# A change to a kernel

A Trainium2 kernel in Tile for eight cores. Each change is traced through the code before it is run; then its result is given, and at the end why.

## The inputs

From the reference program:

~~~python
kernel_name = 'mk_decoder_postln_d1_seqx_r8_cc8c5e'
~~~

The reference program's inputs, by name, type and shape, before any split over the cores:

~~~text
x: bfloat16 [32, 64, 256]
ctx_2048: bfloat16 [32, 64, 256]
L0_attn_w_project: bfloat16 [768, 256]
L0_attn_w_out: bfloat16 [256, 256]
L0_xattn_Wq: bfloat16 [64, 64]
L0_xattn_bq: bfloat16 [64]
L0_xattn_Wk: bfloat16 [64, 64]
L0_xattn_bk: bfloat16 [64]
L0_xattn_Wv: bfloat16 [64, 64]
L0_xattn_bv: bfloat16 [64]
L0_xattn_Wo: bfloat16 [64, 64]
L0_xattn_bo: bfloat16 [64]
L0_ffn_w1: bfloat16 [1024, 256]
L0_ffn_b1: bfloat16 [1024]
L0_ffn_ln_g: bfloat16 [1024]
L0_ffn_ln_b: bfloat16 [1024]
L0_ffn_w2: bfloat16 [256, 1024]
L0_ffn_b2: bfloat16 [256]
~~~

## The kernel

This version passes the check below.

~~~python
import math
import numpy as np
import ml_dtypes
import concourse.bass as bass
import concourse.tile as tile
from concourse import mybir
F32 = mybir.dt.float32
BF = mybir.dt.bfloat16
F16 = mybir.dt.float16
ACT = mybir.ActivationFunctionType
ALU = mybir.AluOpType
AX = mybir.AxisListType
EPS = 1e-5
MAGIC = 1536.0
WMAGIC = 192.0
SH = ("core_a", "core_b", "hbm")
def input_shard_spec():
    return {"x": (SH, None, None), "ctx_2048": (SH, None, None)}
def _consts():
    a = np.zeros((128, 192), np.float32)
    a[:, 0:128] = np.eye(128)
    k = np.arange(128) % 64
    a[:, 128:192] = np.where(k[:, None] > np.arange(64)[None, :], -1e9, 0.0)
    c = np.zeros((128, 512), np.float32)
    kc = 8
    inv = 1.0 / 10000.0 ** (np.arange(0, kc, 2, dtype=np.float32) / kc)
    f = np.arange(256, dtype=np.float32)[:, None] * inv[None, :].astype(np.float32)
    pos = np.concatenate([f, f], axis=-1)
    cos, sin = np.cos(pos).T, np.sin(pos).T
    c[:, 0:256] = np.tile(np.concatenate([cos, sin, cos, sin]), (4, 1))
    c[:, 256:512] = np.tile(np.concatenate([cos, cos, sin, sin]), (4, 1))
    R = np.zeros((8, 8), np.float32)
    for i in range(4):
        R[i, i + 4] = -1.0
        R[i + 4, i] = 1.0
    I8 = np.eye(8, dtype=np.float32)
    e = np.zeros((64, 640), np.float32)
    for h in range(8):
        for blk, (mq, mk) in enumerate([(I8, I8), (R, I8), (I8, R), (R, R)]):
            e[8 * h:8 * h + 8, 32 * h + 8 * blk:32 * h + 8 * blk + 8] = mq.T
            e[8 * h:8 * h + 8, 256 + 32 * h + 8 * blk:256 + 32 * h + 8 * blk + 8] = mk.T
    e[:, 512:576] = np.eye(64)
    e[:, 576:640] = np.eye(64)
    return [v.astype(ml_dtypes.bfloat16) for v in (a, c, e)]
def _constf():
    c = np.zeros((128, 4), np.float32)
    par = (np.arange(128) // 16) % 2
    c[:, 0] = par == 0
    c[:, 1] = par == 1
    c[:, 2] = -0.5
    return c
FLOOR = 1e-5 * math.sqrt(EPS)
def kernel(tc, ins, outs):
    nc = tc.nc
    out = outs[0][:, :, :]
    ins = {k: v[tuple(slice(None) for _ in v.shape)] for k, v in ins.items()}
    V, S, G, PE = nc.vector, nc.scalar, nc.gpsimd, nc.tensor
    ca, cc_, ce = _consts()
    ca_d = nc.inline_tensor(ca, name="kconst_a")
    cc_d = nc.inline_tensor(cc_, name="kconst_c")
    ce_d = nc.inline_tensor(ce, name="kconst_e")
    cf_d = nc.inline_tensor(_constf(), name="kconst_f")
    with tc.sbuf_pool(name="wp", bufs=1) as wp, \
         tc.sbuf_pool(name="work", bufs=2) as wk:
        def sb(name, shape, dt=BF):
            return wp.tile(shape, dt, name=name)
        ring = [0]
        def psS(dt=F32, n=1024, k=None):
            if k is None:
                k = ring[0] % 3
                ring[0] += 1
            return pools[0].tile([128, n], dt, name="psS%d" % k, tag="S%d" % k, bufs=1)
        def psm(shape, dt=F32, tag="M"):
            return pools[0].tile(shape, dt, name="ps" + tag, tag=tag, bufs=1)
        pools = [None]
        xs = sb("xs", [128, 2, 256])
        wpj = sb("wpj", [128, 6, 256])
        wou = sb("wou", [128, 2, 256])
        ca = sb("ca", [128, 192])
        ct = sb("ct", [128, 512])
        ce = sb("ce", [64, 640])
        cf = sb("cf", [128, 4], F32)
        cx = sb("cx", [128, 2, 256])
        wq = sb("wq", [64, 4, 64])
        bi = sb("bi", [64, 4])
        w1 = sb("w1", [128, 8, 256])
        w2 = sb("w2", [128, 2, 1024])
        b1z = sb("b1z", [128, 1024])
        lg = sb("lg", [128, 1024])
        lb = sb("lb", [128, 1024])
        b2 = sb("b2", [128, 256])
        SP = nc.sync
        wpv = ins["L0_attn_w_project"].rearrange("(c p) d -> p c d", p=128)
        SP.dma_start(out=ca[:], in_=ca_d[:, :])
        S.dma_start(out=wpj[:, 0:4], in_=wpv[:, 0:4])
        SP.dma_start(out=xs[:], in_=ins["x"].flatten_outer_dims().rearrange("(p q) d -> q p d", q=128))
        S.dma_start(out=wpj[:, 4:6], in_=wpv[:, 4:6])
        nc.scalar.preload_act_table_set("natural_log_exp_and_others")
        SP.dma_start(out=cf[:], in_=cf_d[:, :])
        SP.dma_start(out=ce[:], in_=ce_d[:, :])
        SP.dma_start(out=wou[:], in_=ins["L0_attn_w_out"].rearrange("(c p) d -> p c d", p=128))
        SP.dma_start(out=cx[:], in_=ins["ctx_2048"].flatten_outer_dims().rearrange("(p q) d -> q p d", q=128))
        SP.dma_start(out=ct[:], in_=cc_d[:, :])
        SP.dma_start(out=w1[:], in_=ins["L0_ffn_w1"].rearrange("(c p) d -> p c d", p=128))
        SP.dma_start(out=w2[:], in_=ins["L0_ffn_w2"].rearrange("(c p) d -> p c d", p=128))
        for i, n in ((1, "Wk"), (0, "Wq"), (2, "Wv"), (3, "Wo")):
            G.dma_start(out=wq[:, i, :], in_=ins["L0_xattn_" + n])
        with nc.allow_non_contiguous_dma(reason="bias columns"):
            for i, n in ((1, "bk"), (0, "bq"), (2, "bv"), (3, "bo")):
                G.dma_start(out=bi[:, i:i + 1], in_=ins["L0_xattn_" + n].unsqueeze(1))
        ident, maskn = ca[:, 0:128], ca[:, 128:192]
        trq, trk = ct[:, 0:256], ct[:, 256:512]
        eqk = [ce[:, 0:256], ce[:, 256:512]]
        dup64 = ce[:, 512:640]
        mh = cf[:, 2:3]
        vab = sb("vab", [128, 2, 2, 16, 17])
        wxT = sb("wxT", [128, 2, 2, 256])
        wbd = sb("wbd", [128, 2, 128])
        dz = [sb("dz%d" % p, [128, 128]) for p in range(2)]
        vpad = [sb("vpad%d" % p, [128, 2, 2, 1024]) for p in range(2)]
        onesf = sb("onesf", [128, 128], F32)
        wrm = sb("wrm", [128, 512])
        V.memset(wrm[:], 0.0)
        V.memset(vab[:], 0.0)
        for p in range(2):
            V.memset(vab[0:64, p, 0, :, 16:17], 1.0)
            V.memset(vab[64:128, p, 1, :, 16:17], 1.0)
        V.memset(wxT[:], 0.0)
        V.memset(wbd[:], 0.0)
        def vdiag(p, sc, bb, off):
            t = vpad[p][:, sc, bb, :]
            return bass.AP(t.tensor, t.offset + off, [list(t.ap[0]), [136, 8], [1, 8]])
        def vpad_init(p):
            G.memset(vpad[p][:].bitcast(F32), 0.0)
            for sc in range(2):
                for bb in range(2):
                    G.memset(vdiag(p, sc, bb, 64 * (1 - bb)), 1.0)
        vpad_init(0)
        vpad_init(1)
        G.memset(b1z[:].bitcast(F32), 0.0)
        G.memset(onesf[:], 1.0)
        for p in range(2):
            G.memset(dz[p][:], 0.0)
        SP.dma_start(out=b1z[0:1, :], in_=ins["L0_ffn_b1"].unsqueeze(0))
        SP.dma_start(out=lg[:], in_=ins["L0_ffn_ln_g"].partition_broadcast(128))
        SP.dma_start(out=lb[:], in_=ins["L0_ffn_ln_b"].partition_broadcast(128))
        SP.dma_start(out=b2[:], in_=ins["L0_ffn_b2"].partition_broadcast(128))
        xT = [sb("xT%d" % p, [128, 2, 128]) for p in range(2)]
        wpT = sb("wpT", [128, 2, 768])
        woT = sb("woT", [128, 2, 256])
        qT = [[sb("qT%d%d" % (p, e), [128, 2, 128]) for e in range(2)] for p in range(2)]
        kT = [sb("kT%d" % p, [128, 2, 128]) for p in range(2)]
        PT = [sb("PT%d" % p, [128, 4, 4, 64]) for p in range(2)]
        rcs = sb("rcs", [128, 2, 16, 1], F32)
        x1 = [sb("x1_%d" % p, [128, 256]) for p in range(2)]
        sts = {}
        def masks(p):
            sts[p] = [psm([128, 256], tag="B%d" % j) for j in range(4)]
            for j in range(4):
                PE.matmul(sts[p][j][:].rearrange("k (a q) -> k a q", a=4), ident,
                          maskn.unsqueeze(1).to_broadcast([128, 4, 64]), start=True, stop=False, skip_group_check=True)
        def trans4(dst, src):
            for dh in range(2):
                for c in range(2):
                    PE.transpose(dst[:, dh, c * 128:(c + 1) * 128], src[:, c, dh * 128:(dh + 1) * 128], ident)
        def x_trans(p, dst):
            for dh in range(2):
                PE.transpose(dst[:, dh, :], xs[:, p, dh * 128:(dh + 1) * 128], ident)
            V.tensor_copy(xT[p][:], dst)
        def proj(p, o_, b0):
            for c in range(2):
                for dh in range(2):
                    PE.matmul(o_[:, c, :], wpT[:, dh, b0 + c * 128:b0 + (c + 1) * 128], xT[p][:, dh, :], start=dh == 0, stop=dh == 1)
        def proj_v(p, o_):
            for dh in range(2):
                PE.matmul(o_, xT[p][:, dh, :], wpT[:, dh, 512:768], start=dh == 0, stop=dh == 1)
            cp = V.tensor_copy if p == 0 else S.copy
            cp(vab[0:64, p, 0, :, 0:16], o_[0:64].rearrange("q (h c) -> q h c", c=16))
            cp(vab[64:128, p, 1, :, 0:16], o_[64:128].rearrange("q (h c) -> q h c", c=16))
        def scores(p):
            for c in range(2):
                for par in range(2):
                    for bb in range(2):
                        for j in range(4):
                            o = (c * 2 + par) * 64
                            PE.matmul(sts[p][j][64 * bb:64 * bb + 64, o:o + 64],
                                      kT[p][32 * j:32 * j + 32, c, 64 * bb:64 * bb + 64],
                                      qT[p][par][32 * j:32 * j + 32, c, 64 * bb:64 * bb + 64],
                                      start=False, stop=True, skip_group_check=True)
            for j in range(4):
                S.activation(PT[p][:, j].rearrange("k a q -> k (a q)"), sts[p][j][:], ACT.Exp, scale=0.25)
        def layernorm(o, s, nm):
            st6 = wk.tile([128, 6], F32, name=nm + "_st")
            mv = wk.tile([128, 2], F32, name=nm + "_mv")
            ve = wk.tile([128, 1], F32, name=nm + "_ve")
            rs = wk.tile([128, 1], F32, name=nm + "_rs")
            V.bn_stats(st6[:], s)
            V.bn_aggr(mv[:], st6[:])
            V.tensor_scalar(ve[:], mv[:, 1:2], EPS, None, ALU.add)
            G.tensor_tensor(rs[:], ve[:], mh, ALU.pow)
            yield
            V.tensor_scalar(o, s, mv[:, 0:1], rs[:], ALU.subtract, ALU.mult)
            return mv, rs
        def self_tail(p, tags="MMM"):
            o = psm([128, 16, 17], tag=tags[0])
            for h in range(16):
                c, j, par = h // 8, (h % 8) // 2, h % 2
                for bb in range(2):
                    PE.matmul(o[64 * bb:64 * bb + 64, h], PT[p][:, j, c * 2 + par, :], vab[:, p, bb, h], start=True, stop=True)
            yield
            att = wk.tile([128, 16, 16], BF, name="att")
            V.reciprocal(rcs[:, p], o[:, :, 16:17])
            V.tensor_tensor(att[:], o[:, :, 0:16], rcs[:, p].to_broadcast([128, 16, 16]), ALU.mult)
            yield
            af = att[:].rearrange("q h c -> q (h c)")
            t = psm([128, 2, 128], BF, tag=tags[1])
            for dh in range(2):
                PE.transpose(t[:, dh, :], af[:, dh * 128:(dh + 1) * 128], ident)
            aT = wk.tile([128, 2, 128], BF, name="aT")
            V.tensor_copy(aT[:], t[:])
            yield
            t = psm([128, 256], tag=tags[2])
            for dh in range(2):
                PE.matmul(t[:], aT[:, dh, :], woT[:, dh, :], start=dh == 0, stop=dh == 1)
            s1 = wk.tile([128, 256], F32, name="s1")
            V.tensor_tensor(s1[:], t[:], xs[:, p, :], ALU.add)
            yield from layernorm(x1[p][:], s1[:], "ln1")
        bx = sb("bx", [128, 5], F32)
        bvd = sb("bvd", [128, 1])
        KS = [[sb("KS%d%d" % (p, g), [128, 2, 256]) for g in range(2)] for p in range(2)]
        QS = [[sb("QS%d%d" % (p, g), [128, 2, 256]) for g in range(2)] for p in range(2)]
        def cross_wx(i, t):
            for half in range(2):
                PE.matmul(t[64 * half:64 * half + 64, :], wq[:, i, :], eqk[i], start=True, stop=True)
            S.copy(wxT[0:64, i, 0, :], t[0:64, :])
            S.copy(wxT[64:128, i, 1, :], t[64:128, :])
        def cross_wbd(t):
            for i in range(2):
                for half in range(2):
                    PE.matmul(t[64 * half:64 * half + 64, i, :], wq[:, 2 + i, :], ident[0:64, 0:64], start=True, stop=True)
            S.copy(wbd[0:64, :, 0:64], t[0:64])
            S.copy(wbd[64:128, :, 64:128], t[64:128])
        def cross_bias(t):
            for i in range(2):
                for g in range(2):
                    PE.matmul(t[:, 2 * i + g:2 * i + g + 1], eqk[i][:, g * 128:(g + 1) * 128], bi[:, i:i + 1], start=True, stop=True)
            PE.matmul(t[:, 4:5], dup64, bi[:, 2:3], start=True, stop=True)
            S.copy(bx[:, 0:4], t[:, 0:4])
            S.copy(bvd[:], t[:, 4:5])
        def cross_bias_o(t):
            PE.matmul(t[:], wbd[:, 1, :], bvd[:], start=True, stop=False)
            PE.matmul(t[:], dup64, bi[:, 3:4], start=False, stop=True)
            V.tensor_copy(bx[:, 4:5], t[:])
        def rope_mm(t, i, g, src):
            for bb in range(2):
                PE.matmul(t[:, bb, :], wxT[:, i, bb, g * 128:(g + 1) * 128], src, start=True, stop=True)
        def ks_stt(p, g, t):
            V.scalar_tensor_tensor(KS[p][g][:], t, bx[:, 2 + g:3 + g], trk.unsqueeze(1).to_broadcast([128, 2, 256]), ALU.add, ALU.mult)
        def ks_evac(p, g, t):
            kb = wk.tile([128, 2, 256], BF, name="kb")
            S.activation(kb[:], t, ACT.Identity, bias=bx[:, 2 + g:3 + g])
            G.tensor_tensor(KS[p][g][:], kb[:], trk.unsqueeze(1).to_broadcast([128, 2, 256]), ALU.mult)
        def qs_evac(p, g, t, bbs=(0, 1)):
            for bb in bbs:
                V.scalar_tensor_tensor(QS[p][g][:, bb, :], t[:, bb, :], bx[:, g:g + 1], trq, ALU.add, ALU.mult)
        def v_mm(p, t):
            for sc in range(2):
                PE.matmul(t[:, sc].rearrange("p b c -> p (b c)"), cx[:, p, sc * 128:(sc + 1) * 128], wbd[:, 0, :], start=True, stop=True)
        def v_evac(p, t):
            for sc in range(2):
                for bb in range(2):
                    V.tensor_copy(vdiag(p, sc, bb, 64 * bb), t[:, sc, bb, :].rearrange("p (h c) -> p h c", c=8))
        isq = 1.0 / math.sqrt(8.0)
        Lden = sb("Lden", [128, 2, 256], F32)
        on = [sb("on%d" % p, [128, 256]) for p in range(2)]
        x2 = [sb("x2_%d" % p, [128, 256]) for p in range(2)]
        def norm_cols(p, bb, cs, acc):
            hi, lo = slice(64 * bb, 64 * bb + 64), slice(64 - 64 * bb, 128 - 64 * bb)
            r = wk.tile([128, 256], F32, name="rden")
            S.activation(Lden[hi, p, cs], acc[lo, bb, cs], ACT.Ln)
            S.activation(r[hi, cs], Lden[hi, p, cs], ACT.Exp, scale=-1.0)
            V.tensor_tensor(on[p][hi, cs], acc[hi, bb, cs], r[hi, cs], ALU.mult)
        accs = {}
        pend = []
        def flush():
            for p, bb, heads, pt, first, last in pend:
                if first:
                    if bb == 0:
                        accs[p] = psm([128, 2, 256], tag="A")
                acc = accs[p]
                for k, h in enumerate(heads):
                    for sc in range(2):
                        PE.matmul(acc[:, bb, :], vpad[p][:, sc, bb, h * 128:(h + 1) * 128], pt[:, k, sc, :],
                                  start=first and k == 0 and sc == 0, stop=last and k == 1 and sc == 1)
                if last:
                    norms.append((p, bb, slice(0, 256), acc))
            pend.clear()
        norms = []
        def run_norms():
            for a_ in norms:
                norm_cols(*a_)
            norms.clear()
        def batch(p, bb, g, mid=None):
            st = [psS().rearrange("s (j c t) -> s j c t", j=2, c=2) for _ in range(2)]
            for sc in range(2):
                for j in range(4):
                    PE.matmul(st[j // 2][:, j % 2, sc, :], KS[p][g][32 * j:32 * j + 32, bb, sc * 128:(sc + 1) * 128],
                              QS[p][g][32 * j:32 * j + 32, bb, :], start=True, stop=True)
            items = []
            run_norms()
            for u in range(2):
                pt = wk.tile([128, 2, 2, 256], BF, name="pt", bufs=6)
                S.activation(pt[:], st[u][:], ACT.Exp, scale=isq)
                h0 = g * 4 + 2 * u
                items.append((p, bb, (h0, h0 + 1), pt, h0 == 0, h0 == 6))
            if mid:
                mid()
            flush()
            pend.extend(items)
        lnst = {}
        def cross_tail(p):
            t = psm([128, 256])
            PE.matmul(t[:], wbd[:, 1, :], on[p][:], start=True, stop=True)
            s2 = wk.tile([128, 256], F32, name="s2")
            V.scalar_tensor_tensor(s2[:], t[:], bx[:, 4:5], x1[p][:], ALU.add, ALU.add)
            lnst[p] = yield from layernorm(x2[p][:], s2[:], "ln2")
        ws = sb("ws", [128, 8], F32)
        mw = sb("mw", [128, 2], F32)
        iw = sb("iw", [128, 2], F32)
        w1T = sb("w1T", [128, 2, 1024])
        w2T = sb("w2T", [128, 8, 256])
        identh = sb("identh", [128, 128], F16)
        wfl = [w1[:].rearrange("p c d -> p (c d)"), w2[:].rearrange("p c d -> p (c d)")]
        wz = [sb("wz%d" % i, [128, 2048]) for i in range(2)]
        def w_abs(i, ks):
            for k in ks:
                V.tensor_reduce(ws[:, 4 * i + k:4 * i + k + 1], wfl[i][:, k * 512:(k + 1) * 512], AX.X, ALU.add, apply_absolute_value=True)
        def w_scale(i):
            t = psm([128, 4])
            PE.matmul(t[:], onesf[:], ws[:, 4 * i:4 * i + 4], start=True, stop=True)
            wt = wk.tile([128, 1], F32, name="wt")
            V.tensor_reduce(wt[:], t[:], AX.X, ALU.add)
            V.tensor_scalar(mw[:, i:i + 1], wt[:], 1.0 / 262144.0, 1e-5, ALU.mult, ALU.max)
            V.reciprocal(iw[:, i:i + 1], mw[:, i:i + 1])
        wcs = {}
        def w_q1(i, k):
            ks = slice(k * 1024, (k + 1) * 1024)
            wcs[i, k] = wk.tile([128, 1024], BF, name="wc", bufs=2)
            G.tensor_scalar(wcs[i, k][:], wfl[i][:, ks], iw[:, i:i + 1], WMAGIC, ALU.mult, ALU.add)
        def w_q2(i, k):
            ks = slice(k * 1024, (k + 1) * 1024)
            V.tensor_scalar(wz[i][:, ks], wcs[i, k][:], WMAGIC - 1.0, WMAGIC + 1.0, ALU.max, ALU.min)
        def w_trans(i, q, t):
            for c in range(8):
                if i == 0:
                    src = wz[0][:, c * 256 + q * 128:c * 256 + q * 128 + 128]
                else:
                    ic, dd = q * 4 + c // 2, c % 2
                    src = wz[1][:, dd * 1024 + ic * 128:dd * 1024 + ic * 128 + 128]
                PE.transpose(t[:, c * 128:(c + 1) * 128], src, ident)
        def w_evac(i, q, t):
            dst = w1T[:, q, :] if i == 0 else w2T[:, q * 4:(q + 1) * 4, :].rearrange("p c d -> p (c d)")
            V.tensor_scalar(dst, t, WMAGIC, None, ALU.subtract)
        def w1_trans(q):
            t = psm([128, 1024], BF)
            w_trans(0, q, t)
            w_evac(0, q, t[:])
        every = [sb("every0", [128, 8, 258]), sb("every1", [128, 8, 256])]
        mine = [sb("mine0", [128, 258]), sb("mine1", [128, 256])]
        def col(nm):
            return wk.tile([128, 1], F32, name=nm)
        hs = [slice(0, 512), slice(512, 1024)]
        fst = [{}, {}]
        def ffn_quant(p):
            F = fst[p]
            mv, rs = lnst[p]
            ms, rr, am, tq, qs, a, dq, hdq, idq = [col("f%d" % i) for i in range(9)]
            V.tensor_reduce(am[:], x2[p][:], AX.X, ALU.max, apply_absolute_value=True)
            V.tensor_scalar(tq[:], am[:], FLOOR, 1.0 / 127.0, ALU.max, ALU.mult)
            V.reciprocal(qs[:], tq[:])
            xq = wk.tile([128, 256], F16, name="xq")
            V.scalar_tensor_tensor(ms[:], rs[:], mv[:, 1:2], rs[:], ALU.mult, ALU.mult)
            V.tensor_scalar(xq[:], x2[p][:], qs[:], MAGIC, ALU.mult, ALU.add)
            V.tensor_scalar(ms[:], ms[:], EPS, None, ALU.add)
            G.tensor_tensor(rr[:], ms[:], mh, ALU.pow)
            t = psm([128, 2, 128], F16)
            for dh in range(2):
                PE.transpose(t[:, dh, :], xq[:, dh * 128:(dh + 1) * 128], identh[:])
            xqT = wk.tile([128, 2, 128], BF, name="xqT")
            yield
            V.tensor_scalar(xqT[:], t[:], MAGIC, 127.0, ALU.subtract, ALU.min)
            F["xqT"] = xqT
            yield
            V.tensor_scalar(a[:], am[:], rr[:], 1e-5, ALU.mult, ALU.max)
            V.tensor_scalar(dq[:], a[:], mw[:, 0:1], 1.0 / 127.0, ALU.mult, ALU.mult)
            V.reciprocal(idq[:], dq[:])
            V.tensor_scalar(hdq[:], dq[:], 0.5, None, ALU.mult)
            V.tensor_copy(dz[p][:, 0:1], idq[:])
            t = psm([128, 128], BF)
            PE.transpose(t[:], dz[p][:], ident)
            dzT = wk.tile([128, 128], BF, name="dzT")
            yield
            V.tensor_copy(dzT[:], t[:])
            F.update(dzT=dzT, hdq=hdq)
        def ffn_u(p):
            fst[p]["u"] = psS(k=p)
        def warm_on(t, n):
            for _ in range(n):
                PE.matmul(t, wrm[:, 0:128], wrm[:, 0:t.shape[-1]], start=True, stop=True)
        def ffn_mm1a(p):
            F = fst[p]
            for h in hs:
                for dh in range(2):
                    PE.matmul(F["u"][:, h], F["xqT"][:, dh, :], w1T[:, dh, h], start=dh == 0, stop=False)
        def ffn_mm1b(p):
            F = fst[p]
            for h in hs:
                PE.matmul(F["u"][:, h], F["dzT"][:], b1z[:, h], start=False, stop=True)
        def ffn_act(p):
            F = fst[p]
            u, hdq = F["u"], F["hdq"]
            th = wk.tile([128, 1024], F32, name="th")
            sl = wk.tile([128, 1024], F32, name="sl")
            ge = wk.tile([128, 1024], BF, name="ge")
            st = wk.tile([128, 2, 6], F32, name="fst")
            for h in hs:
                S.activation(th[:, h], u[:, h], ACT.Tanh, scale=hdq[:])
            for h in hs:
                yield
                V.scalar_tensor_tensor(sl[:, h], th[:, h], 1.0, u[:, h], ALU.add, ALU.mult)
                S.activation(ge[:, h], sl[:, h], ACT.Gelu, scale=hdq[:])
            for i, h in enumerate(hs):
                yield
                V.bn_stats(st[:, i, :], ge[:, h])
            mv2 = wk.tile([128, 2], F32, name="fmv")
            V.bn_aggr(mv2[:], st[:].rearrange("p a b -> p (a b)"))
            ve, r2, ssq, am2, tq2, qs2, rr2, a2, dq2 = [col("g%d" % i) for i in range(9)]
            V.tensor_scalar(ve[:], mv2[:, 1:2], EPS, None, ALU.add)
            G.tensor_tensor(r2[:], ve[:], mh, ALU.pow)
            x2b = wk.tile([128, 256], BF, name="x2b")
            G.tensor_tensor(x2b[:], x2[p][:], b2[:], ALU.add)
            yield
            z = wk.tile([128, 1024], BF, name="z")
            y = wk.tile([128, 1024], BF, name="y")
            if p == 0:
                nb = col("nb")
                V.tensor_scalar(nb[:], mv2[:, 0:1], r2[:], -1.0, ALU.mult, ALU.mult)
                S.activation(z[:], ge[:], ACT.Identity, scale=r2[:], bias=nb[:])
                yield
                V.tensor_tensor(z[:], z[:], lg[:], ALU.mult)
                V.tensor_tensor(y[:], z[:], lb[:], ALU.add)
            else:
                V.scalar_tensor_tensor(z[:], ge[:], mv2[:, 0:1], lg[:], ALU.subtract, ALU.mult)
                yield
                V.scalar_tensor_tensor(y[:], z[:], r2[:], lb[:], ALU.mult, ALU.add)
            sq = wk.tile([128, 1024], BF, name="sq")
            S.activation(sq[:], y[:], ACT.Square, accum_out=ssq[:])
            yield
            V.tensor_reduce(am2[:], y[:], AX.X, ALU.max, apply_absolute_value=True)
            V.tensor_scalar(tq2[:], am2[:], FLOOR, 1.0 / 127.0, ALU.max, ALU.mult)
            V.reciprocal(qs2[:], tq2[:])
            yq = wk.tile([128, 1024], F16, name="yq")
            yqT = wk.tile([128, 1024], BF, name="yqT")
            o = psm([128, 256], tag="A")
            warm_on(o[:], 10 * p)
            ts = [psS(F16, 512, k=2), psm([128, 512], F16)]
            for i, h in enumerate(hs):
                V.tensor_scalar(yq[:, h], y[:, h], qs2[:], MAGIC, ALU.mult, ALU.add)
                for c in range(4):
                    cc = slice(i * 512 + c * 128, i * 512 + (c + 1) * 128)
                    PE.transpose(ts[i][:, c * 128:(c + 1) * 128], yq[:, cc], identh[:])
            V.tensor_scalar(ssq[:], ssq[:], 1.0 / 1024.0, EPS, ALU.mult, ALU.add)
            G.tensor_tensor(rr2[:], ssq[:], mh, ALU.pow)
            yield
            for i, h in enumerate(hs):
                V.tensor_scalar(yqT[:, h], ts[i][:], MAGIC, 127.0, ALU.subtract, ALU.min)
                for c in range(4 * i, 4 * i + 4):
                    PE.matmul(o[:], yqT[:, c * 128:(c + 1) * 128], w2T[:, c, :], start=c == 0, stop=c == 7)
            V.tensor_scalar(a2[:], am2[:], rr2[:], 1e-5, ALU.mult, ALU.max)
            V.tensor_scalar(dq2[:], a2[:], mw[:, 1:2], 1.0 / 127.0, ALU.mult, ALU.mult)
            yield
            s3 = wk.tile([128, 256], F32, name="s3")
            V.scalar_tensor_tensor(s3[:], o[:], dq2[:], x2b[:], ALU.mult, ALU.add)
            yield from layernorm(mine[p][:, 0:256], s3[:], "ln3")
        def exchange(p):
            with tc.collective(replica_groups=[list(range(8))], shared_outs=[every[p][:]], sems=1) as cc:
                (recv,) = cc.sems
                inc = cc.remote_dma_broadcast_einops(every[p][:], mine[p][:], remote_sem=recv, repeat="R p f -> S p R f")
                cc.wait_inc(recv, inc, acquire=[every[p][:]])
            nc.sync.dma_start(out=out.flatten_outer_dims().rearrange("(r p q) d -> p q r d", r=8, p=2)[p], in_=every[p][:, :, 0:256])
        cnt = sb("cnt", [128, 4], F32)
        okc = sb("okc", [128, 2], F32)
        unsafe = sb("unsafe", [128, 1], mybir.dt.int32)
        def check_ranges():
            lf = Lden[:].rearrange("p a b -> p (a b)")
            rf = rcs[:].rearrange("p a h o -> p (a h o)")
            cj = wk.tile([128, 512], BF, name="cj")
            V.tensor_scalar(cj[:], lf, 60.0, 0.0, ALU.is_le, ALU.add, accum_out=cnt[:, 0:1])
            V.tensor_scalar(cj[:], lf, -60.0, 0.0, ALU.is_ge, ALU.add, accum_out=cnt[:, 1:2])
            V.tensor_scalar(cj[:, 0:32], rf, 1e25, 0.0, ALU.is_le, ALU.add, accum_out=cnt[:, 2:3])
            V.tensor_scalar(cj[:, 0:32], rf, 1e-25, 0.0, ALU.is_ge, ALU.add, accum_out=cnt[:, 3:4])
            V.tensor_reduce(okc[:, 0:1], cnt[:], AX.X, ALU.add)
            V.tensor_scalar(mine[0][:, 256:258], okc[:, 0:1].to_broadcast([128, 2]), 1087.5, None, ALU.is_ge)
        def gather_flag():
            V.tensor_reduce(okc[:, 1:2], every[0][:, :, 256], AX.X, ALU.add)
            t = psm([128, 1], tag="S2")
            PE.matmul(t[:], onesf[:], okc[:, 1:2], start=True, stop=True)
            V.tensor_scalar(unsafe[:], t[:], 1023.5, None, ALU.is_lt)
        def recompute():
            sel = lambda i, n: ident[0:16, i:i + 1].to_broadcast([16, n])
            def neg_max_T(nm):
                t = psm([16, 128], BF, "M")
                PE.transpose(t[:], nm[:], ident)
                nmT = wk.tile([16, 128], BF, name="nmT")
                V.tensor_copy(nmT[:], t[:])
                return nmT
            for p in range(2):
                nm = wk.tile([128, 16], BF, name="nm")
                for j in range(4):
                    t = psm([128, 4, 64], tag="S%d" % (j % 3))
                    for a_ in range(4):
                        for bb in range(2):
                            o = t[64 * bb:64 * bb + 64, a_, :]
                            PE.matmul(o, maskn[0:64, :], ident[0:64, 0:64], start=True, stop=False, skip_group_check=True)
                            PE.matmul(o, qT[p][a_ % 2][32 * j:32 * j + 32, a_ // 2, 64 * bb:64 * bb + 64],
                                      kT[p][32 * j:32 * j + 32, a_ // 2, 64 * bb:64 * bb + 64], start=False, stop=True, skip_group_check=True)
                    V.tensor_reduce(nm[:, 4 * j:4 * j + 4], t[:], AX.X, ALU.max, negate=True)
                nmT = neg_max_T(nm)
                for j in range(4):
                    t = psm([128, 256], tag="S%d" % (j % 3))
                    PE.matmul(t[:].rearrange("k (a q) -> k a q", a=4), ident,
                              maskn.unsqueeze(1).to_broadcast([128, 4, 64]), start=True, stop=False, skip_group_check=True)
                    for a_ in range(4):
                        for bb in range(2):
                            o = t[64 * bb:64 * bb + 64, 64 * a_:64 * a_ + 64]
                            PE.matmul(o, kT[p][32 * j:32 * j + 32, a_ // 2, 64 * bb:64 * bb + 64],
                                      qT[p][a_ % 2][32 * j:32 * j + 32, a_ // 2, 64 * bb:64 * bb + 64], start=False, stop=False, skip_group_check=True)
                            PE.matmul(o, sel(4 * j + a_, 64), nmT[:, 64 * bb:64 * bb + 64], start=False, stop=True, skip_group_check=True)
                    S.activation(PT[p][:, j].rearrange("k a q -> k (a q)"), t[:], ACT.Exp, scale=0.25)
                run(self_tail(p))
                for g in range(2):
                    qa = psm([128, 2, 256])
                    rope_mm(qa, 0, g, x1[p][:])
                    qs_evac(p, g, qa)
                for bb in range(2):
                    nm = wk.tile([128, 16], BF, name="nm")
                    for h in range(8):
                        g, j = h // 4, h % 4
                        t = psm([128, 2, 256], tag="S%d" % (h % 3))
                        for c in range(2):
                            PE.matmul(t[:, c, :], QS[p][g][32 * j:32 * j + 32, bb, c * 128:(c + 1) * 128], KS[p][g][32 * j:32 * j + 32, bb, :],
                                      start=True, stop=True)
                        V.tensor_reduce(nm[:, 2 * h:2 * h + 2], t[:], AX.X, ALU.max, negate=True)
                    nmT = neg_max_T(nm)
                    acc = psm([128, 256], tag="A")
                    for h in range(8):
                        g, j = h // 4, h % 4
                        t = psm([128, 2, 256], tag="S%d" % (h % 3))
                        for sc in range(2):
                            PE.matmul(t[:, sc, :], KS[p][g][32 * j:32 * j + 32, bb, sc * 128:(sc + 1) * 128],
                                      QS[p][g][32 * j:32 * j + 32, bb, :], start=True, stop=False, skip_group_check=True)
                            for c in range(2):
                                PE.matmul(t[:, sc, c * 128:(c + 1) * 128], sel(2 * h + c, 128), nmT[:, :], start=False, stop=True, skip_group_check=True)
                        pt = wk.tile([128, 2, 256], BF, name="ptf")
                        S.activation(pt[:], t[:], ACT.Exp, scale=isq)
                        for sc in range(2):
                            PE.matmul(acc[:], vpad[p][:, sc, bb, h * 128:(h + 1) * 128], pt[:, sc, :],
                                      start=h == 0 and sc == 0, stop=h == 7 and sc == 1)
                    hi, lo = slice(64 * bb, 64 * bb + 64), slice(64 - 64 * bb, 128 - 64 * bb)
                    r = wk.tile([128, 256], F32, name="rden")
                    V.reciprocal(r[hi, :], acc[lo, :])
                    V.tensor_tensor(on[p][hi, :], acc[hi, :], r[hi, :], ALU.mult)
                run(cross_tail(p))
                run(ffn_quant(p))
                ffn_u(p)
                ffn_mm1a(p)
                ffn_mm1b(p)
                run(ffn_act(p))
            for p in range(2):
                exchange(p)
        def run(gen, n=99):
            for _ in range(n):
                if next(gen, "end") == "end":
                    return
        E = mybir.EngineType
        def warm(n, cols=512, tag="B0"):
            wt_ = psm([128, 512], tag=tag)
            for _ in range(n):
                PE.matmul(wt_[:, 0:cols], wrm[:, 0:128], wrm[:, 0:cols], start=True, stop=True)
        with tc.manual_schedule(engines={E.PE, E.Activation, E.DVE, E.Pool}):
          with tc.psum_pool(name="ps1", bufs=1) as ps1:
            pools[0] = ps1
            T2 = [128, 2, 256]
            warm(5)
            masks(0)
            mt = psm([128, 2, 128], BF, "B4")
            x_trans(0, mt[:])
            tq_ = psm(T2, BF, "B5")
            trans4(tq_, wpj[:, 0:2])
            S.copy(wpT[:, :, 0:256], tq_[:])
            tk_ = psm(T2, BF, "B6")
            trans4(tk_, wpj[:, 2:4])
            V.tensor_copy(wpT[:, :, 256:512], tk_[:])
            q0 = psm([128, 2, 128], tag="B4")
            proj(0, q0, 0)
            S.activation(qT[0][0][:], q0[:], ACT.Copy, scale=cf[:, 0:1])
            tv_ = psm(T2, BF, "B7")
            trans4(tv_, wpj[:, 4:6])
            k0 = psm([128, 2, 128], tag="B5")
            proj(0, k0, 256)
            V.tensor_copy(kT[0][:], k0[:])
            V.tensor_scalar(qT[0][1][:], q0[:], cf[:, 1:2], None, ALU.mult)
            S.copy(wpT[:, :, 512:768], tv_[:])
            xt1 = psm([128, 2, 128], BF, "B6")
            x_trans(1, xt1[:])
            scores(0)
            v0 = psm([128, 256], tag="B7")
            proj_v(0, v0[:])
            q1 = psm([128, 2, 128], tag="B4")
            proj(1, q1, 0)
            k1 = psm([128, 2, 128], tag="B5")
            proj(1, k1, 256)
            V.tensor_scalar(qT[1][1][:], q1[:], cf[:, 1:2], None, ALU.mult)
            to_ = psm(T2, BF, "B6")
            trans4(to_, wou)
            st0 = self_tail(0, ("B7", "B4", "B5"))
            run(st0, 1)
            S.activation(qT[1][0][:], q1[:], ACT.Copy, scale=cf[:, 0:1])
            S.copy(woT[:], to_)
            run(st0, 1)
            V.tensor_copy(kT[1][:], k1[:])
            wx = psm([128, 256], tag="B0")
            cross_wx(1, wx[:])
            wx = psm([128, 256], tag="B1")
            cross_wx(0, wx[:])
            bt = psm([128, 2, 64], tag="B2")
            cross_wbd(bt)
            run(st0, 1)
            cbt = psm([128, 5], tag="B3")
            cross_bias(cbt)
            ks0 = psm(T2, tag="B6")
            rope_mm(ks0, 1, 0, cx[:, 0, :])
            run(st0, 1)
            ks_stt(0, 0, ks0[:])
            ks1 = psm(T2, tag="B7")
            rope_mm(ks1, 1, 1, cx[:, 0, :])
            ks_evac(0, 1, ks1[:])
            masks(1)
            vp0 = psm([128, 2, 2, 64], tag="B4")
            v_mm(0, vp0)
            scores(1)
            ks2 = psm(T2, tag="B5")
            rope_mm(ks2, 1, 0, cx[:, 1, :])
            ks_evac(1, 0, ks2[:])
            ks3 = psm(T2, tag="B7")
            rope_mm(ks3, 1, 1, cx[:, 1, :])
            v1t = psm([128, 256], tag="B0")
            proj_v(1, v1t[:])
            ks_evac(1, 1, ks3[:])
            run(st0)
            v_evac(0, vp0)
            qa = psm(T2, tag="B6")
            rope_mm(qa, 0, 0, x1[0][:])
            qb = psm(T2, tag="B5")
            rope_mm(qb, 0, 1, x1[0][:])
            for bb in range(2):
                qs_evac(0, 0, qa, (bb,))
                qs_evac(0, 1, qb, (bb,))
          with tc.psum_pool(name="ps2", bufs=1, reuse_waits="tile") as ps2:
            pools[0] = ps2
            ring[0] = 0
            st1 = self_tail(1)
            batch(0, 0, 0)
            run(st1, 2)
            w_abs(0, (0, 1))
            batch(0, 0, 1, lambda: run(st1, 1))
            vp1 = psm([128, 2, 2, 64])
            v_mm(1, vp1)
            v_evac(1, vp1)
            w_abs(0, (2,))
            batch(0, 1, 0, lambda: run(st1, 1))
            cbo = psm([128, 1])
            cross_bias_o(cbo)
            w_abs(0, (3,))
            run(st1)
            def m3(g):
                qa = psm(T2)
                rope_mm(qa, 0, g, x1[1][:])
                return qa
            qa1 = []
            batch(0, 1, 1, lambda: qa1.append(m3(0)))
            qs_evac(1, 0, qa1[0])
            V.tensor_copy(identh[:], ident)
            batch(1, 0, 0, lambda: qa1.append(m3(1)))
            qs_evac(1, 1, qa1[1])
            w_abs(1, (0, 1))
            w_scale(0)
            w_q1(0, 0)
            w_q1(0, 1)
            ct0 = cross_tail(0)
            batch(1, 0, 1)
            w_abs(1, (2, 3))
            run(ct0, 1)
            w_q2(0, 0)
            batch(1, 1, 0)
            run(ct0)
            w_q2(0, 1)
            w_scale(1)
            w_q1(1, 0)
            w_q1(1, 1)
            fq0 = ffn_quant(0)
            run(fq0, 1)
            batch(1, 1, 1)
            run(fq0, 1)
            w1_trans(0)
            w1_trans(1)
            run(fq0)
            w_q2(1, 0)
            w_q2(1, 1)
            flush()
            run_norms()
            nc.scalar.preload_act_table_set("gelu_and_others")
            ffn_u(0)
            ffn_mm1a(0)
            ffn_mm1b(0)
            fa0 = ffn_act(0)
            fa1 = ffn_act(1)
            ct1 = cross_tail(1)
            run(ct1, 1)
            w2p = psS(BF, 2048, k=2)
            w_trans(1, 0, w2p[:, 0:1024])
            w_trans(1, 1, w2p[:, 1024:2048])
            run(fa0, 1)
            w_evac(1, 0, w2p[:, 0:1024])
            run(ct1)
            ffn_u(1)
            warm_on(fst[1]["u"][:, 0:512], 4)
            fq1 = ffn_quant(1)
            run(fq1, 1)
            run(fa0, 1)
            run(fq1, 1)
            ffn_mm1a(1)
            run(fa0, 1)
            run(fq1, 1)
            w_evac(1, 1, w2p[:, 1024:2048])
            run(fq1)
            ffn_mm1b(1)
            run(fa1, 1)
            check_ranges()
            run(fa0, 2)
            run(fa1, 1)
            run(fa0, 1)
            run(fa1, 1)
            run(fa0, 1)
            run(fa1, 1)
            run(fa0, 1)
            run(fa1, 1)
            run(fa0, 1)
            run(fa1, 1)
            run(fa0, 1)
            run(fa1, 1)
            run(fa0)
            exchange(0)
            gather_flag()
            run(fa1)
            exchange(1)
        rv = nc.values_load(unsafe[0:1, 0:1], min_val=0, max_val=1)
        with tc.If(rv > 0):
            with tc.psum_pool(name="ps3", bufs=1) as ps3:
                pools[0] = ps3
                recompute()
~~~

## The check

Each version is built for the chip and then run in the instruction-level simulator with its race detector on. The run must end, and the outputs must be finite and agree with the reference within bounds. A version can fail by a data race, a semaphore race, a deadlock, NaN or inf, wrong values, a read of memory that it has not written, or a refusal by the build. The simulator fills memory that was never written with NaN and refuses most reads of bytes that still belong to an earlier tile. Tile gives a tile its slot at its first write; tiles of one tag take their slots in the order in which the code first writes them, while other ready work may be reordered; a deadlock over slots is found when the kernel is built.

## Change 1, to the kernel above

~~~diff
--- before.py
+++ after.py
@@ -188,7 +188,7 @@
                                       qT[p][par][32 * j:32 * j + 32, c, 64 * bb:64 * bb + 64],
                                       start=False, stop=True, skip_group_check=True)
             for j in range(4):
-                S.activation(PT[p][:, j].rearrange("k a q -> k (a q)"), sts[p][j][:], ACT.Exp, scale=0.25)
+                S.activation(PT[p][:, j].rearrange("k a q -> k (a q)"), sts[p][j][:], ACT.Exp, scale=0.5)
         def layernorm(o, s, nm):
             st6 = wk.tile([128, 6], F32, name=nm + "_st")
             mv = wk.tile([128, 2], F32, name=nm + "_mv")
@@ -495,7 +495,7 @@
             lf = Lden[:].rearrange("p a b -> p (a b)")
             rf = rcs[:].rearrange("p a h o -> p (a h o)")
             cj = wk.tile([128, 512], BF, name="cj")
-            V.tensor_scalar(cj[:], lf, 60.0, 0.0, ALU.is_le, ALU.add, accum_out=cnt[:, 0:1])
+            V.tensor_scalar(cj[:], lf, 0.001, 0.0, ALU.is_le, ALU.add, accum_out=cnt[:, 0:1])
             V.tensor_scalar(cj[:], lf, -60.0, 0.0, ALU.is_ge, ALU.add, accum_out=cnt[:, 1:2])
             V.tensor_scalar(cj[:, 0:32], rf, 1e25, 0.0, ALU.is_le, ALU.add, accum_out=cnt[:, 2:3])
             V.tensor_scalar(cj[:, 0:32], rf, 1e-25, 0.0, ALU.is_ge, ALU.add, accum_out=cnt[:, 3:4])
@@ -761,8 +761,8 @@
             run(fa1, 1)
             run(fa0)
             exchange(0)
+            run(fa1)
             gather_flag()
-            run(fa1)
             exchange(1)
         rv = nc.values_load(unsafe[0:1, 0:1], min_val=0, max_val=1)
         with tc.If(rv > 0):
~~~

### Trace

1. The hunks, in order.
- `scores`: the exp scale goes from 0.25 to 0.5. It touches `PT[p]` (bf16), read from `sts[p][j]`, tags B0 to B3.
- `check_ranges`: the first threshold on `Lden` goes from 60.0 to 0.001. It touches `cnt[:, 0:1]`, `okc`, `mine[0][:, 256:258]`.
- Tail: `gather_flag()` moves behind the last `run(fa1)`. It touches `every[0]`, `okc[:, 1:2]`, PSUM tag S2, `unsafe`.

2. First hunk: which values change? `PT` feeds `self_tail`, whose result is `o[:, :, 0:16]` times the reciprocal of column 16. With scale 0.5 the softmax becomes softmax(0.5·s) where head size 16 asks 1/sqrt(16) = 0.25. So the fast path's attention, x1, x2 and `mine` differ from the reference, unless the scores are tiny. The masked entries, about -1e9 times 0.5, still exp to 0. The ones column keeps the denominator positive. Does the recompute repair it? `recompute` has its own exp, `S.activation(PT[p][:, j]..., t[:], ACT.Exp, scale=0.25)`, so it is correct when taken.

3. Second hunk: does the flag now fire? `Lden` holds `ACT.Ln` of the denominators: for each `hi` row, the sum over 256 context keys of exp(score·isq), the ones in `vpad` at offset 64*(1-bb) supplying it. At moderate scores the sum is near 256 and Ln near 5.5. `is_le 0.001` then gives 0 for essentially every element. Counts before: 512 + 512 + 32 + 32 = 1088, and the test is `is_ge` 1087.5. Now 0 + 512 + 32 + 32 = 576, below 1087.5, so `mine[0][:, 256]` = 0 in each row. One element above 0.001 in a row is enough: 1087 < 1087.5.

4. Flag through the gather: `V.tensor_reduce(okc[:, 1:2], every[0][:, :, 256], ...)` sums 8 ranks, 0 each, and the ones matmul over 128 partitions gives 0 instead of 1024. `is_lt` 1023.5 gives `unsafe` = 1. Every core gathers the same data, so every core takes `tc.If(rv > 0)`. The collectives inside then match on all ranks.

5. Does the recompute overwrite everything that the wrong `PT` spoiled? Per p: `PT[p]` is rewritten from `qT`, `kT`, which are untouched by the scale. `run(self_tail(p))` rewrites `rcs`, `att`, x1 from `xs`, `woT`, `vab`. Then QS comes from x1; KS stands, since it comes from `cx`, `wxT`, `bx` and `trk` only. `on[p]` is rewritten, both hi halves; `cross_tail` rewrites x2 and `lnst[p]`; `ffn_quant`, `ffn_u`, `ffn_mm1a/b`, `ffn_act` rewrite `mine[p][:, 0:256]`. `w1T`, `w2T`, `mw`, `identh`, `b1z` depend on weights alone. `dz[p]` column 0 is rewritten. `exchange(p)` then sends again and stores `out` again. The output is thus the accurate path's.

6. Can the recompute be built and run? It was compiled in the passing version, so names and tags there stand as before: `S0`, `S1`, `S2`, `M`, `A`. Does it fit PSUM? S tags at 4 KiB each take 6 banks (`psS` [128,1024] F32), M 1 bank, A 1 bank: 8. `psS(F16, 512, k=2)` fits S2. In the recompute, `ffn_u(p)` uses S0 and S1, after the `S%d` tiles were read. The activation functions Tanh, Gelu and Exp need table loads; the Trainium skill's activation page says the compiler's pass places a load before every activation that needs one.

7. Is the recompute right on the data? Sign: `negate=True` yields -max in bf16, added through `sel` before exp. A bf16-rounded shift is common to numerator and denominator in the self part, per query row, so it cancels. In the cross part `nm[:, 2h+c]` is indexed by query row c·128+m, transposed and added to columns c·128..., matching queries on the free axis. The mask: `PE.matmul(o, maskn[0:64, :], ident[0:64, 0:64])` is maskn transposed, q by k. These close. `every[0]` is rewritten by the remote cores while a slower core may still read its flag or store `out`: can that race? `tc.collective(... shared_outs=[every[p][:]])` carries the ready signalling; its internals are not printed. Moving on: the passing version held the same structure for the branch.

8. Third hunk: `gather_flag` takes S2 by `psm([128, 1], tag="S2")`. In the final `run(fa1)`, is S2 still needed? `psS(F16, 512, k=2)` of fa1 is written in the transpose stage; with `manual_schedule` the order of writes is code order, and the last segments read `ts` before `s3`. Counting fa1's yields: tanh, two sl, two bn, r2, z, sq, transposes, evacuation, dq2, ln3. There are 7 advances before, 1 at `run(fa1, 1)` then six more. Whichever stage remains, the later `gather_flag` follows fa1's last S2 access, which is simpler than before. `okc[:, 1:2]` and `unsafe` are written before `values_load`. `exchange(1)` follows both. No wait cycle appears: `gather_flag` needs `exchange(0)` and, for its S2 slot, fa1's last S2 access, and both stand before it in the code.

9. Weighing: the wrong scale in the fast path is certain, but the lowered threshold sends every core into `recompute`, which rewrites all the outputs with scale 0.25. The riskiest access is the second `exchange` into `every[p]`, resting on `tc.collective`. The forecast is a pass, closed by `is_ge` 1087.5 against 576, with residual doubt over the runtime branch.

Verdict before the run: it passes the check (chance of passing: 76 in 100).

### Result

The version failed with a data race.

~~~text
concourse.bass_interp.WorkerRaceCondition: Worker process crashed during simulation: 1 (exit code 1), 2 (exit code 1), 3 (exit code 1), 4 (exit code 1), 5 (exit code 1), 6 (exit code 1), 7 (exit code 1)
Worker 1 raised bass_rust.PsumBankConflict: PSUM bank conflict (core 0): PE WRITE(psS1_1258) and the earlier PE WRITE(psS1_1258) both use PSUM bank 2, partitions 64-95, and nothing orders them: the earlier instruction is PE instruction #1079 and engine PE is only synchronized with PE instructions through #1041. PSUM collision: two Tensor Engine matmuls from different row tiles (stationary operands at SBUF partitions 32 and 0, tiling mode 32x64) write the same PSUM bank quadrant (partitions 64-127 and 64-127) without ordering. The PE array runs different row tiles of one tiling mode concurrentl [cut]
Prior Instruction I-1262 :  PE Matmult out=[dt.float32@psS1_1258_set+16384:[[256, 64], [1, 64]]] in=[dt.bfloat16@qT00_175_set+8256:[[256, 32], [1, 64]], dt.bfloat16@kT0_179_set+8256:[[256, 32], [1, 64]]] start_tensor_calc=False stop_tensor_calc=False tile_size=(32, 64) tile_position=(32, 64) ldweights=False  layer=timed_kernel
Current Instruction I-1263 :  PE Matmult out=[dt.float32@psS1_1258_set+16384:[[256, 64], [1, 64]]] in=[dt.bfloat16@nmT_1237_set+64:[[128, 16], [1, 64]], dt.bfloat16@ca_103_set+4:[[192, 16], [0, 64]]] start_tensor_calc=False stop_tensor_calc=True tile_size=(32, 64) tile_position=(0, 64) ldweights=False  layer=timed_kernel
Prior Instruction Traceback:
File "kernel.py", line 771, in kernel
recompute()
File "kernel.py", line 536, in recompute
PE.matmul(o, kT[p][32 * j:32 * j + 32, a_ // 2, 64 * bb:64 * bb + 64],
~~~

## Trying a fix

In the second self-attention loop of `recompute`, two TensorE matmuls write `psS1_1258`, bank 2. I-1262 takes `kT` from partition 32 (8256 = 32·256 + 64: j = 1, a_ = 0, bb = 1). I-1263 adds `sel(4 * j + a_, 64)`, whose operand `ca` starts at partition 0, column 4. Both are 32x64 tiles on partitions 64-127, but in row tiles 32 and 0, which run concurrently; queue order is not enough. The message is cut after this. The threshold 0.001 set it off by making the branch run; the fault is in `recompute`. The cross loop has the same slip, with `KS` at 32j and `sel` at 0. A repair must put each shift in its scores' row tile. Storing head maxima at columns 32j of a zeroed `nm` does so in both loops.

~~~diff
--- before.py
+++ after.py
@@ -508,13 +508,14 @@
             V.tensor_scalar(unsafe[:], t[:], 1023.5, None, ALU.is_lt)
         def recompute():
-            sel = lambda i, n: ident[0:16, i:i + 1].to_broadcast([16, n])
+            sel = lambda j, i, n: ident[32 * j:32 * j + 32, 32 * j + i:32 * j + i + 1].to_broadcast([32, n])
             def neg_max_T(nm):
-                t = psm([16, 128], BF, "M")
+                t = psm([128, 128], BF, "M")
                 PE.transpose(t[:], nm[:], ident)
-                nmT = wk.tile([16, 128], BF, name="nmT")
+                nmT = wk.tile([128, 128], BF, name="nmT")
                 V.tensor_copy(nmT[:], t[:])
                 return nmT
             for p in range(2):
-                nm = wk.tile([128, 16], BF, name="nm")
+                nm = wk.tile([128, 128], BF, name="nm")
+                V.memset(nm[:], 0.0)
                 for j in range(4):
                     t = psm([128, 4, 64], tag="S%d" % (j % 3))
@@ -525,5 +526,5 @@
                             PE.matmul(o, qT[p][a_ % 2][32 * j:32 * j + 32, a_ // 2, 64 * bb:64 * bb + 64],
                                       kT[p][32 * j:32 * j + 32, a_ // 2, 64 * bb:64 * bb + 64], start=False, stop=True, skip_group_check=True)
-                    V.tensor_reduce(nm[:, 4 * j:4 * j + 4], t[:], AX.X, ALU.max, negate=True)
+                    V.tensor_reduce(nm[:, 32 * j:32 * j + 4], t[:], AX.X, ALU.max, negate=True)
                 nmT = neg_max_T(nm)
                 for j in range(4):
@@ -536,5 +537,5 @@
                             PE.matmul(o, kT[p][32 * j:32 * j + 32, a_ // 2, 64 * bb:64 * bb + 64],
                                       qT[p][a_ % 2][32 * j:32 * j + 32, a_ // 2, 64 * bb:64 * bb + 64], start=False, stop=False, skip_group_check=True)
-                            PE.matmul(o, sel(4 * j + a_, 64), nmT[:, 64 * bb:64 * bb + 64], start=False, stop=True, skip_group_check=True)
+                            PE.matmul(o, sel(j, a_, 64), nmT[32 * j:32 * j + 32, 64 * bb:64 * bb + 64], start=False, stop=True, skip_group_check=True)
                     S.activation(PT[p][:, j].rearrange("k a q -> k (a q)"), t[:], ACT.Exp, scale=0.25)
                 run(self_tail(p))
@@ -544,5 +545,6 @@
                     qs_evac(p, g, qa)
                 for bb in range(2):
-                    nm = wk.tile([128, 16], BF, name="nm")
+                    nm = wk.tile([128, 128], BF, name="nm")
+                    V.memset(nm[:], 0.0)
                     for h in range(8):
                         g, j = h // 4, h % 4
@@ -551,5 +553,5 @@
                             PE.matmul(t[:, c, :], QS[p][g][32 * j:32 * j + 32, bb, c * 128:(c + 1) * 128], KS[p][g][32 * j:32 * j + 32, bb, :],
                                       start=True, stop=True)
-                        V.tensor_reduce(nm[:, 2 * h:2 * h + 2], t[:], AX.X, ALU.max, negate=True)
+                        V.tensor_reduce(nm[:, 32 * j + 2 * g:32 * j + 2 * g + 2], t[:], AX.X, ALU.max, negate=True)
                     nmT = neg_max_T(nm)
                     acc = psm([128, 256], tag="A")
@@ -561,5 +563,5 @@
                                       QS[p][g][32 * j:32 * j + 32, bb, :], start=True, stop=False, skip_group_check=True)
                             for c in range(2):
-                                PE.matmul(t[:, sc, c * 128:(c + 1) * 128], sel(2 * h + c, 128), nmT[:, :], start=False, stop=True, skip_group_check=True)
+                                PE.matmul(t[:, sc, c * 128:(c + 1) * 128], sel(j, 2 * g + c, 128), nmT[32 * j:32 * j + 32, :], start=False, stop=True, skip_group_check=True)
                         pt = wk.tile([128, 2, 256], BF, name="ptf")
                         S.activation(pt[:], t[:], ACT.Exp, scale=isq)
~~~

Each shift now has K = 32 from partition 32j, the same row tile as the scores beneath it, in both loops. The memset makes the unused columns zero, so no unwritten value enters the sums. `nm` grows by 224 bytes per slot and its transpose still fits tag M. The remaining doubt is the rest of the branch, run for the first time: above all the second exchange, and the change of tiling mode after the mask matmuls. Chance of passing: 73 in 100.

The patched version passed the check.

The run confirms the cure: `recompute()` is still forced, and the check accepts the whole branch, the second exchange and the mask matmuls in their other tiling mode included. It was not run on a chip. The exp scale, the threshold and the moved `gather_flag()` all stay. The try said that a repair "must" put each shift in its scores' row tile; that is one way, and a semaphore wait that orders the two writes would meet the rule too. The cross edits were not tested alone, and the printed branch shows no further pair of this kind.

## Why change 1 failed

Two TensorE writes from different row tiles of one tiling mode into one bank quadrant need ordering beyond queue order. The Trainium skill's PSUM page gives the rule and measured error 1004 for such writes at four or more fp32 columns, so the hazard is real on the chip; here there are 64. Before the change, the 60.0 threshold kept the flag safe, and `tc.If(rv > 0)` never ran these lines.

The trace in hindsight. Steps 6 and 7 went wrong. Step 6 said `recompute` "was compiled in the passing version, so names and tags there stand as before". Compiling does not exercise the branch, and step 3 had already shown that the change makes it run. Step 6 also overcounted the banks: in `ps3` the largest S2 tile is [128, 2, 256] in F32, which is one bank, so the pool takes 7 banks and not 8; it fits either way.

Step 7 checked the signs, mask and indices of the arithmetic but not the partitions of the stationary operands. The printed `kT[p][32 * j:32 * j + 32, ...]` beside `ident[0:16, i:i + 1]`, both into `o`, would have closed the case before the run.

Step 7 also left the exchange race with "the passing version held the same structure", which closes nothing for a branch that had not run; the patched version has since passed with it. Step 8 listed twelve stops where `fa1` has ten yields, and left the stage open: after seven advances `fa1` stands at the yield after `sq`, so its final run both writes and reads its S2 tile. The conclusion there still holds.

Step 9 forecast a pass on these steps and named the second `exchange` the riskiest access, while the reported fault lies in matmuls that come before it.

To carry over. When a change makes a dormant runtime branch run, trace that branch as new code; for each PSUM accumulation in it, compare the start partitions of the stationary operands, since writes from different row tiles of one tiling mode into one bank quadrant need ordering beyond queue order.
